# Fused residual add for the last output pair, and an earlier write of the 20-row remainder tile

A Trainium2 kernel in Tile, reviewed for correctness before it was run.

## The reference

~~~python
import numpy as np
import jax
import jax.numpy as jnp
def _softmax(x, axis=-1):
    return jax.nn.softmax(x, axis=axis)
def _gelu(x):
    return jax.nn.gelu(x, approximate=True)
def _silu(x):
    return jax.nn.silu(x)
def _sigmoid(x):
    return jax.nn.sigmoid(x)
def _layernorm(x, axis=-1, eps=1e-5):
    m = jnp.mean(x, axis=axis, keepdims=True)
    v = jnp.var(x, axis=axis, keepdims=True)
    return (x - m) / jnp.sqrt(v + eps)
def _scatter_add(tgt, idx, src, axis=0):
    return tgt.at[idx].add(src)
def _segment_sum(src, seg, n):
    return jax.ops.segment_sum(src, seg, n)
kernel_name = 'mk_adj_preln_d1_adj_1024_bb4573'
def setup_inputs(seed: int = 0):
    np.random.seed(seed)
    _w = jnp.asarray
    def _rec_inputs():
        import jax
        import jax.numpy as jnp
        _gk = jax.random.key(seed)
        x = -0.0002928 + 1 * jax.random.normal(jax.random.fold_in(_gk, 1), (2708, 1024), jnp.float32)
        _a = jax.random.bernoulli(jax.random.fold_in(_gk, 2), 0.0014771, (2708, 2708))
        _af = _a.astype(jnp.float32)
        adj = _af
        return x, adj
    x, adj = _rec_inputs()
    def _L0_gnn_setup():
        import jax, jax.numpy as jnp
        import numpy as np
        import math
        SENT_DIM = 1024
        N_SENT = 4096
        key = jax.random.key(seed)
        ks = jax.random.split(key, 8)
        D = SENT_DIM
        s = 1.0 / math.sqrt(D)
        return {'sent_embed': jax.random.normal(ks[0], (N_SENT, D), dtype=jnp.float32), 'adj_tensor': jax.random.randint(ks[1], (N_SENT, N_SENT), 0, 2).astype(jnp.float32), 'W_q': jax.random.uniform(ks[2], (D, D), jnp.float32, -s, s), 'b_q': jax.random.uniform(ks[3], (D,), jnp.float32, -s, s), 'W_k': jax.random.uniform(ks[4], (D, D), jnp.float32, -s, s), 'b_k': jax.random.uniform(ks[5], (D,), jnp.float32, -s, s), 'W_v': jax.random.uniform(ks[6], (D, D), jnp.float32, -s, s), 'b_v': jax.random.uniform(ks[7], (D,), jnp.float32, -s, s)}
    _L0_gnn_all = _L0_gnn_setup()
    _L0_gnn_in = {k: v for k, v in _L0_gnn_all.items() if k in ('W_q', 'b_q', 'W_k', 'b_k', 'W_v', 'b_v', )}
    del _L0_gnn_all
    return {
        "x": x,
        "adj": adj,
        "L0_gnn_W_q": _L0_gnn_in["W_q"],
        "L0_gnn_b_q": _L0_gnn_in["b_q"],
        "L0_gnn_W_k": _L0_gnn_in["W_k"],
        "L0_gnn_b_k": _L0_gnn_in["b_k"],
        "L0_gnn_W_v": _L0_gnn_in["W_v"],
        "L0_gnn_b_v": _L0_gnn_in["b_v"],
    }
def reference(x, adj, L0_gnn_W_q, L0_gnn_b_q, L0_gnn_W_k, L0_gnn_b_k, L0_gnn_W_v, L0_gnn_b_v):
    import jax
    import jax.numpy as jnp
    def _L0_gnn_ref(sent_embed, adj_tensor, W_q, b_q, W_k, b_k, W_v, b_v):
        import jax, jax.numpy as jnp
        import numpy as np
        import math
        SENT_DIM = 1024
        N_SENT = 4096
        q = sent_embed @ W_q.T + b_q
        k = sent_embed @ W_k.T + b_k
        v = sent_embed @ W_v.T + b_v
        scale = 1.0 / math.sqrt(sent_embed.shape[-1])
        z = scale * (q @ k.T)
        spare_z = z * adj_tensor
        spare_z = jnp.where(spare_z == 0.0, jnp.asarray(-10000.0, spare_z.dtype), spare_z)
        attn = jax.nn.softmax(spare_z, axis=1)
        out = attn @ v
        return jax.nn.relu(out)
    h = jnp.maximum(_layernorm(x, axis=-1), 0.0)
    x = x + _L0_gnn_ref(h, adj, L0_gnn_W_q, L0_gnn_b_q, L0_gnn_W_k, L0_gnn_b_k, L0_gnn_W_v, L0_gnn_b_v)
    return x
~~~

## The kernel before

This version passed the check below.

Parts that the change does not touch are left out, as marked.

~~~python
import math
from contextlib import ExitStack, nullcontext
import concourse.bass as bass
import concourse.tile as tile
from concourse import mybir
from concourse.masks import make_identity
from concourse._compat import with_exitstack
from concourse.expressions import smin
FT = mybir.dt.float32
U32 = mybir.dt.uint32
I32 = mybir.dt.int32
U16 = mybir.dt.uint16
AF = mybir.ActivationFunctionType
ALU = mybir.AluOpType
AX = mybir.AxisListType
P = 128
NB = 512
WQ = 1
EPS = 1e-5
MASKED = -10000.0
SLOTS = 16
PARTS = 4
RATE = 0.0014771
TW = 18
ROWS = 7
HIGH = 11
EMPTY = (10, 20)
EARLY = 11
NONE = 1e-30
FAR = 20.0
WIDE = 8
LIGHT = 4
ROOT = 32
BATCHES = ((0, 3), (4, 7), (8, 11), (12, 15), (16, 19), (20, 20), (21, 21))
def slot_counts(n, count):
    nodes = 2708
    pmf = [math.comb(nodes, k) * RATE**k * (1 - RATE) ** (nodes - k) for k in range(SLOTS + 1)]
    counts = []
    for t in range(count):
        k = 1
        while k < SLOTS:
            above = max(0.0, 1.0 - sum(pmf[: k + 1]))
            if n * above < 0.01 if t == 0 else n * above + 4 * math.sqrt(n * above * (1 - above)) <= t * P:
                break
# ... lines 45 to 60 left out
):
    nc = tc.nc
    N, D = x.shape
    DC = D // P
    NH = D // NB
    scale = 1.0 / math.sqrt(D)
    tiles = [(t, min(P, N - t)) for t in range(0, N, P)]
    NT = len(tiles)
    FULL = N // P
    REST = N - FULL * P
    assert REST
    K = slot_counts(EARLY * P, EARLY) + slot_counts(N - EARLY * P, FULL - EARLY) + [0]
    PW = N // PARTS
# ... lines 74 to 76 left out
    const = ctx.enter_context(tc.tile_pool(name="const", bufs=1, side="left"))
    dram = ctx.enter_context(tc.tile_pool(name="dram", bufs=1, space=bass.MemoryType.DRAM))
    psum = ctx.enter_context(tc.tile_pool(name="psum", bufs=4, space=bass.MemoryType.PSUM))
    h_dram = dram.tile([N, D], FT, name="h_dram")
    q_dram = dram.tile([EARLY * P, D], FT, name="q_dram")
    q_late = dram.tile([(FULL - EARLY) * P, D], FT, name="q_late")
    u_dram = dram.tile([FULL * P, D], FT, name="u_dram")
    m_dram = dram.tile([2, 2, P, 4, NB], FT, name="m_dram")
    tv_dram = dram.tile([4, P, 4, NB], FT, name="tv_dram")
    bp_dram = dram.tile([1, D], FT, name="bp_dram")
    parts = [(0, EARLY), (EARLY, NT)]
    tab_dram = [dram.tile([size, TW], FT, name=f"tab_dram{i}") for i, size in enumerate((EARLY * P, N - EARLY * P))]
    tail_dram = dram.tile([1, D], FT, name="tail_dram")
    ident = const.tile([P, P], FT, name="ident")
    make_identity(nc, ident)
    minus = const.tile([P, 4], FT, name="minus")
    nc.gpsimd.memset(minus, -0.5)
    ones = const.tile([P, P], FT, name="ones")
    nc.gpsimd.memset(ones, 1.0)
    before = const.tile([P, P], FT, name="before")
    nc.gpsimd.affine_select(before, ones, pattern=[[1, P]], compare_op=ALU.is_ge, fill=0.0,
                            base=-1, channel_multiplier=-1)
    bq_sb = const.tile([P, DC], FT, name="bq_sb")
    bk_sb = const.tile([P, DC], FT, name="bk_sb")
    bp_sb = const.tile([P, D], FT, name="bp_sb")
    bb_sb = const.tile([P, 1], FT, name="bb_sb")
    hsum = const.tile([P, D], FT, name="hsum")
    nc.gpsimd.memset(hsum, 0.0)
    keys = const.tile([P, NT, SLOTS], FT, name="keys")
    valid = keys
    nc.vector.memset(keys, 0.0)
    total = const.tile([P, NT], FT, name="total")
    nc.vector.memset(total, 0.0)
    tab = const.tile([P, NT, TW], FT, name="tab")
    ptab = tab
    deg = const.tile([P, NT], FT, name="deg")
    bad = const.tile([P, NT], FT, name="bad")
    cap = const.tile([P, NT], FT, name="cap")
    past = const.tile([P, NT], FT, name="past")
    zall = const.tile([P, NT, SLOTS], FT, name="zall")
    nc.vector.memset(zall, 1.0)
    some_edge = const.tile([P, NT], FT, name="some_edge")
    nc.vector.memset(some_edge, 1.0)
    for t in EMPTY + (NT - 1,):
        nc.vector.memset(some_edge[:, t:t + 1], 0.0)
    large = const.tile([P, 2], FT, name="large")
    pos_i = const.tile([P, NT], U32, name="pos_i")
    rows_i = const.tile([P, NT], I32, name="rows_i")
    nc.gpsimd.iota(rows_i, pattern=[[P, NT]], base=0, channel_multiplier=1)
    nc.vector.memset(tab, 0.0)
    nc.vector.tensor_copy(tab.bitcast(U32)[:, :, SLOTS:SLOTS + 1], rows_i.unsqueeze(2))
    nc.vector.tensor_copy(past, rows_i)
    nc.vector.tensor_scalar(past, past, float(N) - 0.5, float(SLOTS + 1), op0=ALU.is_gt, op1=ALU.mult)
    ND = SLOTS + 2
    down_i = const.tile([P, ND], I32, name="down_i")
    nc.gpsimd.iota(down_i, pattern=[[-1, ND]], base=SLOTS, channel_multiplier=0)
    down = const.tile([P, ND], FT, name="down")
    nc.vector.tensor_copy(down, down_i)
    t = 0
    while t < NT:
        e = t
        while e < NT and K[e] == K[t]:
            e += 1
        nc.vector.memset(cap[:, t:e], float(K[t]))
        t = e
    nc.gpsimd.affine_select(cap[:, NT - 2:NT - 1], cap[:, NT - 2:NT - 1], pattern=[[0, 1]], compare_op=ALU.is_ge,
                            fill=0.0, base=P - 2, channel_multiplier=-1)
    many = const.tile([P, 1], FT, name="many")
    flag = const.tile([P, 1], I32, name="flag")
    first_i = const.tile([P, PARTS, 8], I32, name="first_i")
    nc.gpsimd.iota(first_i, pattern=[[-PW, PARTS], [0, 8]], base=N, channel_multiplier=0)
    first = const.tile([P, PARTS, 8], FT, name="first")
    nc.vector.tensor_copy(first, first_i)
    ph = ExitStack()
    core = ph.enter_context(tc.tile_pool(name="core", bufs=1, side="right"))
    M = core.tile([P, 2, 2, 4, NB], FT, name="M")
    work = ph.enter_context(tc.tile_pool(name="work", bufs=3, side="right"))
    stat = ph.enter_context(tc.tile_pool(name="stat", bufs=4, side="right"))
    search = ExitStack()
    edge = search.enter_context(tc.tile_pool(name="edge", bufs=1, side="right"))
    adj_sb = []
    for i in range(3):
        adj_sb.append(edge.tile([P, PARTS, PW + 8], FT, name=f"adj{i}"))
        nc.vector.memset(adj_sb[i][:, :, PW:], 1.0)
    def row_tile(name):
        return work.tile([P, D], FT, tag="row", name=name, bufs=ROWS)
    def stats(group):
        G = len(group)
        mv = stat.tile([P, 4, 2], FT, tag="mv", name="mv")
# ... lines 166 to 168 left out
        for i, t in enumerate(group):
            t0, n = tiles[t]
            if EARLY + 4 <= t < EARLY + 7:
                xt = work.tile([P, D], FT, tag="q", name=f"x_{t}", bufs=4)
            elif t >= FULL - 1:
                xt = work.tile([P, D], FT, tag="hT", name=f"x_{t}", bufs=2)
# ... lines 175 to 182 left out
            st = stat.tile([P, NH, 6], FT, tag="st", name="st")
# ... lines 184 to 187 left out
    def moments(t):
        group, xs, mv = next(g for g in normed.values() if t in g[0])
        i = t - group[0]
        junk = work.tile([P, D], mybir.dt.uint8, tag="junk", name="junk_x", bufs=1)
# ... lines 192 to 194 left out
    def root(first):
        group, xs, mv = normed.pop(first)
        G = len(group)
        r = stat.tile([P, 5, 4], FT, tag="r", name="r")
# ... lines 199 to 273 left out
    def counted(t):
        a, n = loaded(t)
        sized = edge.tile([P, PARTS, PW], mybir.dt.uint8, tag="sized", name="sized")
        nc.scalar.activation(sized[:n], a[:n, :, :PW], AF.Abs, accum_out=total[:n, t:t + 1])
    def found(t):
        a, n = loaded(t)
        first_t = next(b[0] for b in BATCHES if b[0] <= t <= b[1])
        if t == first_t:
            seen.append(stat.tile([P, 4, PARTS, 8], U32, tag="at", name="at", bufs=2))
# ... lines 283 to 285 left out
    def listed(t):
        first_t, last_t = next(b for b in BATCHES if b[0] <= t <= b[1])
        G = last_t - first_t + 1
        n = tiles[t][1]
        at = seen[-1]
        if t == last_t:
            cand = stat.tile([P, 4, PARTS * 8], FT, tag="cand", name="cand", bufs=2)
# ... lines 293 to 297 left out
            for i in range(G):
                nc.vector.max(keys[:n, first_t + i, 0:8], cand[:n, i])
                nc.vector.match_replace(cand[:n, i], keys[:n, first_t + i, 0:8], cand[:n, i], 0.0)
                nc.vector.max(keys[:n, first_t + i, 8:16], cand[:n, i])
    def half_turned(xt, s):
        pt = psum.tile([P, 4, P], FT, tag="tp", name="pt")
# ... lines 304 to 307 left out
    def turned(xt, name):
        hT = work.tile([P, D], FT, tag="hT", name=f"T_{name}", bufs=2).rearrange("p (c q) -> p c q", q=P)
# ... lines 310 to 317 left out
    tp = low.enter_context(tc.tile_pool(name="tp", bufs=1, side="left", reuse_waits="tile"))
    wlow = tp.tile([P, DC, D], FT, name="wlow")
    T = wlow.rearrange("p (k a) (b w) -> p k (a b) w", a=2, b=2)
    H = DC // 2
# ... lines 322 to 328 left out
    with tc.tile_pool(name="w", bufs=1, side="left") as wp:
        nc.gpsimd.dma_start(bk_sb, bk)
        nc.gpsimd.dma_start(bq_sb, bq)
        wq_sb = [wlow[:, o] for o in range(H)] + [wp.tile([P, D], FT, name=f"wq{o}") for o in range(H, DC)]
        wk_sb = [wlow[:, H + o] for o in range(H)] + [wp.tile([P, D], FT, name=f"wk{o}") for o in range(H, DC)]
# ... lines 334 to 339 left out
        t1 = [work.tile([P, D], FT, tag="hT", name=f"t1_{k}", bufs=2) for k in range(2)]
# ... lines 341 to 349 left out
        def term(bank, i, a, b, first=False, only=range(H)):
            for o in only:
                mm = nc.tensor.matmul(bank, a_tile(o + H * a[0], a[1], i), b(o), start=first and o == 0,
                                      stop=(o == H - 1), skip_group_check=True)
            return mm
# ... lines 355 to 366 left out
        acc_b = work.tile([P, D], FT, tag="q", name="acc_b", bufs=4)
        bb = stat.tile([P, DC], FT, tag="bb", name="bb", bufs=1)
        part = stat.tile([P, 3], FT, tag="part", name="part", bufs=1)
        sq = stat.tile([P, DC], FT, tag="sq", name="sq", bufs=1)
        def squares(lo, hi):
            for o in range(lo, hi):
                junk = work.tile([P, D], mybir.dt.uint8, tag="junk", name="junk_w", bufs=1)
                nc.scalar.activation(junk, wq_sb[o], AF.Square, accum_out=sq[:, o:o + 1])
        X = [psum.tile([P, NB], FT, tag="acc", name=f"ps_x{i}") for i in range(H)]
        Y = [psum.tile([P, NB], FT, tag="tp", name=f"ps_y{i}") for i in range(H)]
# ... lines 377 to 419 left out
        Z = [psum.tile([P, NB], FT, tag="acc", name=f"ps_z{i}") for i in range(H)]
# ... lines 421 to 450 left out
        for i in range(H):
            if i == 1:
                for half in range(NH):
                    ps = psum.tile([P, NB], FT, tag="acc", name="ps_v")
# ... lines 455 to 461 left out
    half = low.enter_context(tc.tile_pool(name="half", bufs=1, side="left", reuse_waits="tile"))
    def small(name):
        return half.tile([P, NB], FT, tag="half", name=name, bufs=14)
    def gather(dst, src, t, w, n, skip=False):
        off = bass.IndirectOffsetOnAxis(ap=ptab.bitcast(U32)[:n, t, w:w + 1], axis=0)
        if skip:
# ... lines 468 to 471 left out
    FIRST = EARLY // 2
    def first_rows(n):
        rows_of[FIRST + n] = [row_tile(f"qr_{t}") for t in (EARLY + 2 * n, EARLY + 2 * n + 1)]
        for k, row in enumerate(rows_of[FIRST + n]):
            last = gather(row, h_dram[:, :], EARLY + 2 * n + k, SLOTS, P)
        return last
    def tiles_of(lo, hi):
# ... lines 479 to 490 left out
    def reload(lo, hi):
# ... lines 492 to 496 left out
        for load in loads:
            for put in puts[lo >= EARLY]:
                tc.add_manual_dep(load.ins, put.ins.name,
# ... lines 500 to 503 left out
    def counts(lo, hi):
        n = hi - lo
        s1, s2 = [work.tile([P, D], FT, tag="hT", name=name, bufs=2) for name in ("sort", "hot")]
        sorting[:] = s1, s2
        found = s1[:, 0:n * SLOTS].rearrange("p (t s) -> p t s", s=SLOTS)
        nc.vector.tensor_scalar(found, keys[:, lo:hi], 0.0, None, op0=ALU.is_gt)
        nc.vector.tensor_reduce(bad[:, lo:hi], found, AX.X, ALU.add)
        nc.vector.tensor_copy(tab[:, lo:hi, SLOTS + 1:SLOTS + 2], bad[:, lo:hi].unsqueeze(2))
        nc.vector.tensor_sub(deg[:, lo:hi], bad[:, lo:hi], past[:, lo:hi])
        nc.vector.tensor_scalar_max(deg[:, lo:hi], deg[:, lo:hi], -1.0)
        nc.vector.tensor_tensor(s2[:, 0:ND * n].rearrange("p (d t) -> p d t", d=ND),
                                deg[:, lo:hi].unsqueeze(1).to_broadcast([P, ND, n]),
                                down.unsqueeze(2).to_broadcast([P, ND, n]), op=ALU.is_equal)
        nc.vector.tensor_scalar(tab.bitcast(U32)[:, lo:hi, 0:SLOTS], keys[:, lo:hi], -1.0, float(N), op0=ALU.mult, op1=ALU.add)
    def sort(lo, hi):
        s1, s2 = sorting
        W = ND * (hi - lo)
        hot = s2[:, 0:W]
        ps_in = psum.tile([P, NB], FT, tag="tp", name="ps_in")
        nc.tensor.matmul(ps_in[:, :W], before, hot, start=True, stop=True)
        ps_all = psum.tile([P, NB], FT, tag="tp", name="ps_all")
# ... lines 525 to 527 left out
        run = s1[:, W:2 * W]
        nc.vector.tensor_tensor_scan(run, cnt, cnt, 0.0, op0=ALU.add, op1=ALU.max)
        nc.vector.tensor_sub(run, run, cnt)
        nc.vector.tensor_add(run, run, ps_in[:, :W])
# ... lines 532 to 534 left out
    def entered():
        with tc.issue_after(put(EARLY, NT).ins):
            late = reload(EARLY, NT)
        with tc.issue_after(late.ins):
            rows = first_rows(0)
# ... lines 540 to 567 left out
    def banks_for(row):
        return_ = []
        for h in range(NH):
            return_.append(psum.tile([P, NB], FT, tag="acc", name=f"ps{h}"))
# ... lines 572 to 583 left out
    ps = psum.tile([P, NB], FT, tag="tp", name="ps_b")
# ... lines 585 to 596 left out
    def searched():
        nc.vector.tensor_tensor(bad, bad, total, op=ALU.not_equal)
        search.close()
        att = ph.enter_context(tc.tile_pool(name="att", bufs=1, side="right", reuse_waits="tile"))
        for i in range(HIGH):
            slots.append(att.tile([P, D], FT, name=f"g{i}"))
# ... lines 603 to 605 left out
        for i in range(8, HIGH):
            nc.gpsimd.memset(slots[i], 0.0)
        assert len(adj_loads) == NT
        free.extend([M.rearrange("p i j (a c) w -> p i j a (c w)", a=2)[:, 0, 1, a, :] for a in range(2)] + slots[8:])
    def ts_of_wv(lo, hi):
# ... lines 611 to 621 left out
    outs = []
    def scatter(y, t, n):
        to = nc.gpsimd.indirect_dma_start(
            out=out, out_offset=bass.IndirectOffsetOnAxis(ap=ptab.bitcast(U32)[:n, t, SLOTS:SLOTS + 1], axis=0),
            in_=y[:n], in_offset=None)
        for other in outs:
# ... lines 628 to 632 left out
    def fetch(t):
# ... lines 634 to 636 left out
        tq[t] = work.tile([P, D], FT, tag="hT", name=f"pq_{t}", bufs=2)
        if t < EARLY:
            got = gather(tq[t], q_dram[:, :], t, SLOTS, P)
            if t == order[0]:
                first_q.append(got)
        else:
            nc.gpsimd.dma_start(tq[t], q_late[(t - EARLY) * P:(t - EARLY + 1) * P, :])
    def fill():
        while wanted and free:
            t, s = wanted.pop(0)
            g = free.pop(0)
            with tc.issue_after(first_q[0].ins) if first_q else nullcontext():
                gather(g, h_dram[:, :], t, s, P, skip=True)
            g_of[t].append(g)
    def chained(step):
        with tc.issue_after(chain[-1].ins):
            chain.append(step())
    def scores(t, then):
        k = K[t]
        at[t] = list(range(k))
        for s in range(k):
            fill()
            junk = work.tile([P, D], mybir.dt.uint8, tag="junk", name="junk2", bufs=1)
# ... lines 660 to 672 left out
        w = stat.tile([P, SLOTS + 1], FT, tag="w", name=f"w_{t}")
# ... lines 674 to 676 left out
    def weights(t):
# ... lines 678 to 680 left out
        m = stat.tile([P, 4], FT, tag="m", name=f"m_{t}")
        coef = stat.tile([P, SLOTS], FT, tag="coef", name="coef")
        u = row_tile(f"u_{t}")
        if t in EMPTY:
# ... lines 685 to 688 left out
            nc.vector.tensor_add(w[:, 1:1 + k], w[:, 1:1 + k], coef[:, :k])
            nc.vector.tensor_reduce(m[:, 0:1], w[:, 0:1 + k], AX.X, ALU.max, negate=True)
            nc.scalar.activation(w[:, 0:1 + k], w[:, 0:1 + k], AF.Exp, bias=m[:, 0:1], accum_out=m[:, 1:2])
            nc.vector.scalar_tensor_tensor(m[:, 2:3], w[:, 0:1], float(N - 1 - k), m[:, 1:2], op0=ALU.mult, op1=ALU.add)
# ... lines 693 to 719 left out
    def attention(order):
# ... lines 721 to 724 left out
        with tc.issue_after(chain[-1].ins):
            for lo, hi in parts:
                nc.vector.tensor_scalar(valid[:, lo:hi], ptab.bitcast(U32)[:, lo:hi, 0:SLOTS], float(N) - 0.5, NONE,
                                        op0=ALU.is_lt, op1=ALU.max)
        free.extend(slots[:8])
        fill()
# ... lines 731 to 734 left out
        for i, t in enumerate(order):
            nxt = after[i]
            ahead = nxt is not None and K[t] + K[nxt] <= HIGH + 1
            part = scores(nxt, after[i + 1]) if nxt is not None else iter(())
            if ahead:
# ... lines 740 to 754 left out
    def near(t):
        return t == alone or any(t in unit[1:] for unit in units[:now[0] + 3] if unit[0] == "o")
    def advance(us):
        spent[0] -= us
# ... lines 759 to 768 left out
    def opened(n):
        if n not in banks_of:
            return
        X, Z = banks_of[n]
        ops = ops_of[n][0]
        add_block(X, ops["a11"], M[:, 0, 0])
        Y = psum.tile([P, NB], FT, tag="acc", name="psy")
        nc.scalar.copy(Y, X)
        products.append(add_block(Z, ops["s1"], T[:, 0]))
        p5 = small("p5")
        nc.scalar.copy(p5, Z)
        opened_of[n] = Y, p5
    def between(n):
        if n == FIRST - 1:
            single["first"] = one_started(single["banks"], single[0])
        elif n == len(units) - 1:
            single["first"] = one_started(single["banks"], single["turned"][:, 0:4, :])
        else:
            opened(n + 1)
    def one_started(banks, a):
        X, Z = banks
# ... lines 790 to 793 left out
    def multiply(n, results, after):
        X, Z = banks_of.pop(n)
        ops = ops_of.pop(n)[0]
        Y, p5 = opened_of.pop(n)
        after(0)
        after(1)
        products.append(add_block(Y, ops["s2"], T[:, 1]))
        u2 = small("u2")
        nc.scalar.copy(u2, Y)
        after(2)
        add_block(X, ops["a12"], M[:, 1, 0])
        results[0](X)
        after(3)
        add_block(Z, ops["s4"], M[:, 1, 1])
        results[2](Z, u2)
        after(4)
        products.append(add_block(Y, ops["s3"], T[:, 2]))
        results[1](Y, p5)
        after(5)
        between(n)
        add_block(Y, ops["a22"], T[:, 3])
        results[3](Y)
        if n == FIRST - 1:
            single_query()
            opened(n + 1)
        after(6)
    lo, hi = slice(0, NB), slice(NB, D)
    def q_results(ta, tb):
        qa = work.tile([P, D], FT, tag="q", name=f"q_{ta}", bufs=4)
        qb = work.tile([P, D], FT, tag="q", name=f"q_{tb}", bufs=4)
        def store(q, t):
            dst = q_dram[t * P:(t + 1) * P, :] if t < EARLY else q_late[(t - EARLY) * P:(t - EARLY + 1) * P, :]
            (nc.scalar if t < 4 else nc.sync).dma_start(dst, q)
            formed.add(t)
        def c11(X):
            nc.scalar.copy(qa[:, lo], X)
        def c22(Y, p5):
            behind.append(nc.vector.tensor_add(qb[:, hi], Y, p5))
        def c12(Z, u2):
            behind.append(nc.vector.tensor_add(qa[:, hi], Z, u2))
            if ta >= EARLY:
                store(qa, ta)
        def c21(Y):
            nc.scalar.copy(qb[:, lo], Y)
            if ta < EARLY:
                store(qa, ta)
            store(qb, tb)
        return c11, c22, c12, c21
    def add_x(y, t, n=P):
        off = bass.IndirectOffsetOnAxis(ap=ptab.bitcast(U32)[:n, t, SLOTS:SLOTS + 1], axis=0)
        return nc.gpsimd.indirect_dma_start(out=y[:n], out_offset=None, in_=x, in_offset=off, compute_op=ALU.add)
    def o_results(ta, tb):
        ya = work.tile([P, D], FT, tag="q", name=f"y_{ta}", bufs=4)
        yb = work.tile([P, D], FT, tag="q", name=f"y_{tb}", bufs=4)
        def c11(X):
            nc.scalar.activation(ya[:, lo], X, AF.Relu)
        def c22(Y, p5):
            nc.vector.tensor_add(p5, Y, p5)
            nc.scalar.activation(yb[:, hi], p5, AF.Relu)
        def c12(Z, u2):
            nc.vector.tensor_add(u2, Z, u2)
            nc.scalar.activation(ya[:, hi], u2, AF.Relu)
            if ta == NT - 2:
                nc.sync.dma_start(tail_dram, ya[P - 1:, :])
            send(add_x(ya, ta))
            sent.append((ya, ta))
        def c21(Y):
            nc.scalar.activation(yb[:, lo], Y, AF.Relu)
            send(add_x(yb, tb))
            sent.append((yb, tb))
        return c11, c22, c12, c21
    sent = []
    def send(behind):
        while sent:
            y, t = sent.pop(0)
            with tc.issue_after(behind.ins):
                scatter(y, t, P)
    def tail(t):
        n = tiles[t][1]
        y = work.tile([P, D], FT, tag="q", name=f"y_{t}", bufs=4)
        nc.sync.dma_start(y[:n], tail_dram.to_broadcast([n, D]))
        add_x(y, t, n)
        scatter(y, t, n)
    def of_wv(i, j):
        return wv[j][:, i * 4:(i + 1) * 4, :]
    q_pairs = [(t, t + 1) for t in range(0, EARLY - 1, 2)] + [(t, t + 1) for t in range(EARLY, FULL, 2)]
    o_pairs = [(order[i], order[i + 1]) for i in range(0, FULL - 1, 2)]
    alone = order[-1]
    units = [("q",) + p for p in q_pairs] + [("o",) + p for p in o_pairs]
    def load_rows(unit):
        kind, *pair = unit
        rows = []
        for t in pair:
            if t in held:
                rows.append(held.pop(t))
                continue
            rows.append(row_tile(f"{kind}r_{t}"))
            if kind == "q":
                gather(rows[-1], h_dram[:, :], t, SLOTS, P)
            else:
                assert t in done, (t, done)
                nc.sync.dma_start(rows[-1], u_dram[t * P:(t + 1) * P, :])
        return rows
# ... lines 897 to 899 left out
    def all_rows():
        for h in range(NH):
            ps_h = psum.tile([P, NB], FT, tag="tp", name="ps_h")
# ... lines 903 to 911 left out
    def single_query():
        X, Z = single["banks"]
        q = work.tile([P, D], FT, tag="q", name="q_single", bufs=4)
# ... lines 915 to 929 left out
    for n, unit in enumerate(units):
        kind, ta, tb = unit
        now[0] = n
        if n == FIRST:
            ordered.close()
            ordered.enter_context(tc.manual_schedule(engines={mybir.EngineType.DVE}))
            nc.sync.dma_start(bp_dram, bp_sb[0:1, :])
        share = (20.0 if kind == "q" else 19.0) / 7
        nxt = units[n + 1] if n + 1 < len(units) else None
        results = (q_results if kind == "q" else o_results)(ta, tb)
        def after(i):
            if (n, i) in steps_ahead:
                follow(steps_ahead[n, i])
            if (n, i) == (3, 2):
                counts(EARLY, NT)
            if (n, i) == (3, 3):
                with tc.issue_after(products[-1].ins):
                    placed.append(sort(EARLY, NT))
                entered()
            if (n, i) in ((4, 1), (4, 2)):
# ... lines 950 to 952 left out
            if (n, i) == (FIRST - 1, 6):
                chain.append(behind[-1])
                next(stream)
            if (n, i) >= (FIRST, 1):
                advance(share)
            if nxt is not None:
                if n == FIRST - 1 and i in (0, 2):
                    single_turned(i // 2)
                if i == (3 if n in (0, FIRST - 1) else 0):
                    ops_of[n + 1] = blocks(*rows_of[n + 1], nc.gpsimd if n + 1 < FIRST - 1 else None)
                    if n != FIRST - 1:
                        ops_of[n + 1][1]()
                if n != FIRST - 1 and i == (4 if n == 0 else 2):
                    ops_of[n + 1][2]()
                    rows_of.pop(n + 1)
                    if n == last_q - 1:
                        all_rows()
                if i == 3:
                    if n == FIRST - 1:
                        single["banks"] = banks_for(bp_sb)
                    else:
                        banks_of[n + 1] = banks_for(bp_sb)
                if i == 4 and n + 2 < FIRST:
                    natural_rows(n + 2)
                if i == (2 if n == FIRST else 4) and n + 2 >= FIRST and n + 2 < len(units) and n + 2 not in rows_of:
                    while units[n + 2][0] == "o" and not done.issuperset(units[n + 2][1:]):
                        advance(1.0)
                    rows_of[n + 2] = load_rows(units[n + 2])
            if (n, i) in steps_at:
                follow(steps_at[n, i])
            if (n, i) == (3, 4):
                searched()
            if nxt is None and i == 1:
                while alone not in done:
                    advance(1.0)
                r, = load_rows(("o", alone))
                single["turned"] = turned(r, "alone")
            if nxt is None and i == 3:
                single["banks"] = banks_for(bp_sb)
            if n == last_q - 1 and i == 4:
                nc.sync.dma_start(bp_sb, bv.to_broadcast([P, D]))
                nc.vector.tensor_sub(bp_sb[:, NB:], bp_sb[:, NB:], bp_sb[:, :NB])
            for k, at in enumerate(((0, 0), (0, 1), (0, 3), (0, 4), (0, 5), (0, 6), (1, 2))):
                if (n - last_q, i) == at:
                    place, src = ((M[:, 0, 0], of_wv(0, 0)), (T[:, 0], tv_dram[0]), (T[:, 1], tv_dram[1]),
                                  (M[:, 1, 0], of_wv(1, 0)), (M[:, 1, 1], of_wv(1, 1)), (T[:, 2], tv_dram[2]),
                                  (T[:, 3], tv_dram[3]))[k]
                    nc.sync.dma_start(place, src)
        multiply(n, results, after)
    ordered.close()
    zs = work.tile([P, D], FT, tag="hT", name="zs", bufs=2)
    z1, z2 = zs[:, 0:NT * SLOTS], zs[:, NT * SLOTS:2 * NT * SLOTS]
    flat = zall.rearrange("p t s -> p (t s)")
    with tc.issue_after(chain[-1].ins):
        nc.vector.scalar_tensor_tensor(z1, flat, 0.0, valid.rearrange("p t s -> p (t s)"), op0=ALU.is_equal, op1=ALU.mult)
        nc.vector.tensor_mul(z2, flat, flat)
        nc.vector.scalar_tensor_tensor(z1, z2, FAR * FAR, z1, op0=ALU.is_gt, op1=ALU.add)
        nc.vector.tensor_reduce(many, z1, AX.X, ALU.add)
        nc.vector.scalar_tensor_tensor(some_edge, ptab[:, :, SLOTS + 1], 0.0, some_edge, op0=ALU.is_equal, op1=ALU.mult)
        nc.vector.tensor_tensor(cap, ptab[:, :, SLOTS + 1], cap, op=ALU.is_gt)
        nc.vector.tensor_add(cap, cap, some_edge)
        nc.vector.tensor_add(cap, cap, bad)
        nc.vector.tensor_add(cap[:, 0:2], cap[:, 0:2], large)
        nc.vector.tensor_reduce(deg[:, 0:1], cap, AX.X, ALU.add)
        nc.vector.tensor_add(many, many, deg[:, 0:1])
    ps_f = psum.tile([P, NB], FT, tag="tp", name="ps_f")
    nc.tensor.matmul(ps_f[:, 0:1], ones, many, start=True, stop=True)
    nc.vector.tensor_copy(flag, ps_f[:, 0:1])
    half_i = stat.tile([P, NH], U32, tag="half_i", name="half_i", bufs=1)
    for h in range(NH):
        with tc.issue_after(chain[-1].ins):
            nc.vector.tensor_scalar(half_i[:, h:h + 1], ptab.bitcast(U32)[:, alone, SLOTS:SLOTS + 1], float(NH), float(h),
                                    op0=ALU.mult, op1=ALU.add)
    def scatter_half(h, cols):
        to = nc.gpsimd.indirect_dma_start(
            out=out.rearrange("n (h w) -> (n h) w", h=NH),
            out_offset=bass.IndirectOffsetOnAxis(ap=half_i[:, h:h + 1], axis=0), in_=y[:, cols], in_offset=None)
        for other in outs:
            tc.declare_no_dep(to.ins, other.ins, reason="rows of a permutation")
        outs.append(to)
    y = work.tile([P, D], FT, tag="q", name="y_alone", bufs=4)
    send(gather(y, x, alone, SLOTS, P))
    tail(NT - 1)
    uT, (X, Z), p1 = single["turned"], single["banks"], single["first"]
    add_block(Z, uT[:, 0:4, :], T[:, 0])
    add_block(Z, uT[:, 4:8, :], M[:, 1, 1])
    nc.vector.tensor_add(p1, Z, p1)
    nc.vector.scalar_tensor_tensor(y[:, hi], p1, 0.0, y[:, hi], op0=ALU.max, op1=ALU.add)
    scatter_half(1, hi)
    add_block(X, uT[:, 4:8, :], M[:, 1, 0])
    nc.vector.scalar_tensor_tensor(y[:, lo], X, 0.0, y[:, lo], op0=ALU.max, op1=ALU.add)
    scatter_half(0, lo)
    ph.close()
    low.close()
    some = nc.values_load(flag[0:1, 0:1])
    with tc.If(some > 0):
        with tc.tile_pool(name="mgen", bufs=1, side="right") as mgen:
            weights_q, weights_k = [], []
            for o in range(DC):
                weights_q.append(mgen.tile([P, D], FT, name=f"gq{o}"))
                nc.sync.dma_start(weights_q[o], wq_rows[o * P:(o + 1) * P, :])
                weights_k.append(mgen.tile([P, D], FT, name=f"gk{o}"))
                nc.sync.dma_start(weights_k[o], wk_rows[o * P:(o + 1) * P, :])
            for c in range(DC):
                mrow = mgen.tile([P, D], FT, tag="mrow", name="g_mrow", bufs=2)
                for h in range(NH):
                    ps = psum.tile([P, NB], FT, tag="acc", name="g_pm")
                    for o in range(DC):
                        nc.tensor.matmul(ps, weights_q[o].rearrange("o (p c) -> o c p", c=DC)[:, c, :],
                                         weights_k[o][:, h * NB:(h + 1) * NB], start=(o == 0), stop=(o == DC - 1))
                    pw = P // NH
                    nc.scalar.activation(mrow.rearrange("q (c p) -> q c p", c=DC)[:, :, h * pw:(h + 1) * pw],
                                         ps.rearrange("q (p c) -> q c p", c=DC), AF.Copy, scale=scale)
                nc.sync.dma_start(m_dram[c // 4, :, :, c % 4, :].rearrange("j p w -> p j w"),
                                  mrow.rearrange("p (j w) -> p j w", j=2))
        with tc.tile_pool(name="big", bufs=1, side="right") as big, tc.tile_pool(
            name="gen", bufs=1, side="right"
        ) as gen:
            hT = big.tile([P, DC, N], FT, name="hT_all")
            wv_sb = [big.tile([P, DC, NB], FT, name=f"wv{h}") for h in range(NH)]
            for h in range(NH):
                nc.sync.dma_start(wv_sb[h], wv[h])
            c_sb = big.tile([P, D], FT, name="c_all")
            acc_c = gen.tile([P, D], FT, tag="s", name="g_acc")
            for o in range(DC):
                wt = gen.tile([P, D], FT, tag="ht", name="g_w")
# ... lines 1079 to 1083 left out
            for h in range(NH):
                ps = psum.tile([P, NB], FT, tag="acc", name="g_c")
# ... lines 1086 to 1089 left out
            bv_sb = big.tile([P, D], FT, name="bv_all")
# ... lines 1091 to 1093 left out
            for t, (t0, n) in enumerate(tiles):
                ht = gen.tile([P, D], FT, tag="ht", name="g_h")
                nc.sync.dma_start(ht[:n], h_dram[t0:t0 + n, :])
                for s in range(DC // 4):
                    pt = psum.tile([P, 4, P], FT, tag="tp", name="g_pt")
# ... lines 1099 to 1102 left out
            with tc.For_i(0, NT) as i:
                r0 = nc.snap(smin(i * P, N - P))
                rows = bass.ds(r0, P)
                ht = gen.tile([P, D], FT, tag="ht", name="g_hr")
                nc.sync.dma_start(ht, h_dram[rows, :])
                qT = gen.tile([P, DC, P], FT, tag="qT", name="g_qT")
                for k in range(DC):
                    pt = psum.tile([P, 4, P], FT, tag="tp", name="g_ph")
                    nc.tensor.transpose(pt[:, 0, :], ht[:, k * P:(k + 1) * P], ident)
                    nc.vector.tensor_copy(qT[:, k, :], pt[:, 0, :])
                q = gen.tile([P, D + 1], FT, tag="q", name="g_q")
                junk = gen.tile([P, D], FT, tag="junk", name="g_junk")
# ... lines 1115 to 1117 left out
                aq = [psum.tile([P, NB], FT, tag="acc", name=f"g_q{h}") for h in range(NH)]
                for c in range(DC):
                    mc = gen.tile([P, D], FT, tag="ht", name="g_m")
# ... lines 1121 to 1125 left out
                for h in range(NH):
                    cols = slice(h * NB, (h + 1) * NB)
                    nc.vector.tensor_add(q[:, cols], aq[h], bp_sb[:, cols])
                xr = gen.tile([P, D], FT, tag="xr", name="g_x")
                nc.sync.dma_start(xr, x[rows, :])
                s_ = gen.tile([P, N], FT, tag="s", name="g_s")
                nc.sync.dma_start(s_, adj[rows, :])
                m = gen.tile([P, 4], FT, tag="m", name="g_m")
                qT = gen.tile([P, DC, P], FT, tag="qT", name="g_qT")
                for k in range(DC):
                    pt = psum.tile([P, 4, P], FT, tag="tp", name="g_pq")
                    nc.tensor.transpose(pt[:, 0, :], q[:, k * P:(k + 1) * P], ident)
                    nc.vector.tensor_copy(qT[:, k, :], pt[:, 0, :])
                for b0 in range(0, N, NB):
                    w = min(NB, N - b0)
                    ps = psum.tile([P, NB], FT, tag="acc", name="g_ps")
# ... lines 1142 to 1145 left out
                    pen = gen.tile([P, NB], FT, tag="pen", name="g_pen")
                    nc.vector.tensor_scalar(pen[:, :w], sb, 0.0, MASKED, op0=ALU.is_equal, op1=ALU.mult)
                    nc.vector.tensor_add(sb, sb, pen[:, :w])
                nc.vector.tensor_reduce(m[:, 1:2], s_, AX.X, ALU.max, negate=True)
                nc.scalar.activation(s_, s_, AF.Exp, bias=m[:, 1:2], accum_out=m[:, 2:3])
                nc.vector.reciprocal(m[:, 3:4], m[:, 2:3])
                pT = gen.tile([P, NT, P], FT, tag="pT", name="g_pT")
                for kc, (k0, kn) in enumerate(tiles):
                    pt = psum.tile([P, 4, P], FT, tag="tp", name="g_pp")
                    nc.tensor.transpose(pt[:kn, 0, :], s_[:, k0:k0 + kn], ident)
                    nc.vector.tensor_copy(pT[:kn, kc, :], pt[:kn, 0, :])
                au = [psum.tile([P, NB], FT, tag="acc", name=f"g_u{h}") for h in range(NH)]
                for kc, (k0, kn) in enumerate(tiles):
                    hk = gen.tile([P, D], FT, tag="ht", name="g_hk")
                    nc.sync.dma_start(hk[:kn], h_dram[k0:k0 + kn, :])
                    for h in range(NH):
                        nc.tensor.matmul(au[h], pT[:kn, kc, :], hk[:kn, h * NB:(h + 1) * NB],
                                         start=(kc == 0), stop=(kc == NT - 1))
                u = gen.tile([P, D + 1], FT, tag="q", name="g_uu")
                for h in range(NH):
                    nc.vector.tensor_copy(u[:, h * NB:(h + 1) * NB], au[h])
                for k in range(DC):
                    pt = psum.tile([P, 4, P], FT, tag="tp", name="g_pu")
                    nc.tensor.transpose(pt[:, 0, :], u[:, k * P:(k + 1) * P], ident)
                    nc.vector.tensor_copy(qT[:, k, :], pt[:, 0, :])
                y = gen.tile([P, D], FT, tag="junk", name="g_y")
                for h in range(NH):
                    cols = slice(h * NB, (h + 1) * NB)
                    ps = psum.tile([P, NB], FT, tag="acc", name="g_po")
                    for c in range(DC):
                        nc.tensor.matmul(ps, qT[:, c, :], wv_sb[h][:, c, :], start=(c == 0), stop=(c == DC - 1))
                    nc.vector.scalar_tensor_tensor(y[:, cols], ps, m[:, 3:4], bv_sb[:, cols], op0=ALU.mult, op1=ALU.add)
                nc.vector.scalar_tensor_tensor(y, y, 0.0, xr, op0=ALU.max, op1=ALU.add)
                nc.sync.dma_start(out[rows, :], y)
def _layouts(inputs):
    import numpy as np
    def weight(w, cols):
        w = np.asarray(w).T
        d, e = w.shape
        return w.reshape(d // P, P, e // cols, cols).transpose(2, 1, 0, 3)
    def column(b):
        return np.asarray(b).reshape(-1, P).T
# ... lines 1188 to 1198 left out
def kernel(**inputs):
# ... lines 1200 to 1206 left out
    for name, a in _layouts(inputs).items():
        a = _np.ascontiguousarray(a)
        arrays[f"in_{name}_dram"] = a
        args.append(nc.dram_tensor(f"in_{name}_dram", a.shape, _mybir.dt.from_np(a.dtype), kind="ExternalInput").ap())
    out = nc.dram_tensor("out_0_dram", inputs["x"].shape, FT, kind="ExternalOutput").ap()
# ... lines 1212 to 1216 left out
~~~

## The change

The change shortens the end of the kernel. For the last pair of output tiles, the rows of `x` are gathered into the output tiles before the products finish. VectorE then applies ReLU and the residual add in one instruction per half, and each tile is scattered at once instead of going through an accumulating gather. The remainder tile, whose rows all copy the last row of tile `NT - 2`, is written one unit after that tile's output exists instead of at the very end.

~~~diff
--- before.py
+++ after.py
@@ -844,8 +844,10 @@
         return nc.gpsimd.indirect_dma_start(out=y[:n], out_offset=None, in_=x, in_offset=off, compute_op=ALU.add)
     def o_results(ta, tb):
         ya = work.tile([P, D], FT, tag="q", name=f"y_{ta}", bufs=4)
         yb = work.tile([P, D], FT, tag="q", name=f"y_{tb}", bufs=4)
+        if (ta, tb) == o_pairs[-1]:
+            return ends(ya, ta, yb, tb)
         def c11(X):
             nc.scalar.activation(ya[:, lo], X, AF.Relu)
         def c22(Y, p5):
             nc.vector.tensor_add(p5, Y, p5)
@@ -860,8 +862,26 @@
         def c21(Y):
             nc.scalar.activation(yb[:, lo], Y, AF.Relu)
             send(add_x(yb, tb))
             sent.append((yb, tb))
+        return c11, c22, c12, c21
+    def ends(ya, ta, yb, tb):
+        send(gather(ya, x, ta, SLOTS, P))
+        gather(yb, x, tb, SLOTS, P)
+        def joined_x(y, cols, a):
+            nc.vector.scalar_tensor_tensor(y[:, cols], a, 0.0, y[:, cols], op0=ALU.max, op1=ALU.add)
+        def c11(X):
+            joined_x(ya, lo, X)
+        def c22(Y, p5):
+            nc.vector.tensor_add(p5, Y, p5)
+            joined_x(yb, hi, p5)
+        def c12(Z, u2):
+            nc.vector.tensor_add(u2, Z, u2)
+            joined_x(ya, hi, u2)
+            scatter(ya, ta, P)
+        def c21(Y):
+            joined_x(yb, lo, Y)
+            scatter(yb, tb, P)
         return c11, c22, c12, c21
     sent = []
     def send(behind):
         while sent:
@@ -981,8 +1001,10 @@
             if (n, i) in steps_at:
                 follow(steps_at[n, i])
             if (n, i) == (3, 4):
                 searched()
+            if i == 3 and NT - 2 in units[n - 1][1:] and kind == "o":
+                tail(NT - 1)
             if nxt is None and i == 1:
                 while alone not in done:
                     advance(1.0)
                 r, = load_rows(("o", alone))
@@ -1031,9 +1053,8 @@
             tc.declare_no_dep(to.ins, other.ins, reason="rows of a permutation")
         outs.append(to)
     y = work.tile([P, D], FT, tag="q", name="y_alone", bufs=4)
     send(gather(y, x, alone, SLOTS, P))
-    tail(NT - 1)
     uT, (X, Z), p1 = single["turned"], single["banks"], single["first"]
     add_block(Z, uT[:, 0:4, :], T[:, 0])
     add_block(Z, uT[:, 4:8, :], M[:, 1, 1])
     nc.vector.tensor_add(p1, Z, p1)
~~~

## The check

The check is the build for the chip, then a run in the instruction-level simulator with its race detector on. The run must end, and the outputs must be finite and agree with the reference within bounds. The ways it can end:

A. it passes
B. a data race: two accesses to the same memory (SBUF, PSUM or DRAM) that nothing orders, a PSUM bank conflict among them
C. a semaphore race: a wait that different increments can meet, or an increment or clear that is not ordered with a wait and can change what the wait sees
D. deadlock or hang: instructions wait on each other for ever, whether the build finds the cycle, the simulator stops, or the run times out
E. NaN or inf turns up in an output or on the way
F. wrong values: finite, but they differ from the reference by more than the check allows
G. a read of memory that was never written or still holds another tile's data, or an access out of bounds
H. the build refuses the kernel: no space, an operand or instruction that the hardware rules do not allow, or a check of the builder such as low-precision accumulation
I. the chip stops the program with an error

## The review, before the run

**When `tail` runs (least trusted).** The new call is `if i == 3 and NT - 2 in units[n - 1][1:] and kind == "o": tail(NT - 1)`.

- N is 2708, so FULL = 21, REST = 20, NT = 22 and `NT - 2` = 20.
- The query pairs are (0,1) to (8,9), then `range(EARLY, FULL, 2)` = 11, 13, 15, 17, 19. The last query unit is therefore `units[9] = ("q", 19, 20)`, and `units[10]` is the first "o" unit.
- `kind` is unpacked from `unit`, which is `units[n]`. It says nothing about the kind of `units[n - 1]`.
- At n = 0, `units[-1]` is the last unit, but `kind` is "q", so nothing fires.
- At n = 10, i = 3, the previous unit's tiles are (19, 20) and `kind` is "o". The condition holds, so `tail(21)` is traced here.
- It fires again one unit after the "o" unit that holds tile 20, which is the intended call.

**`tail_dram`.** Its only writer is `if ta == NT - 2: nc.sync.dma_start(tail_dram, ya[P - 1:, :])`, in `c12` of the "o" unit that holds tile 20. That unit is number 10 or later. Even if it is unit 10, `multiply` calls `after(3)` before `results[2](Z, u2)`.

So the first `tail` issues `nc.sync.dma_start(y[:n], tail_dram.to_broadcast([n, D]))` before any write of `tail_dram` in program order. Tile has no producer to order this read after. It can only make the later write wait for the read. The DRAM tile has only NaN fill. `add_x` would add `x` to that, and `scatter` would send 20 rows of it to `out`. The old code called `tail` once, after every unit, so it was safe.

**Double scatter.** The two calls scatter the same 20 rows through `ptab[:n, 21, SLOTS]`. Scatters are declared free of dependences on each other as "rows of a permutation", which is no longer true for this pair. The Trainium skill's DMA page says two DMAs on one queue are not ordered in their writes. Reuse of the "q" slots may order the two indirectly, so this is a second suspicion that comes after the first.

**Slots of tag "q", 4 buffers.**
- In unit 10 the order of first writes is ya, y_21, yb, and then the next unit's ya. The tail tile is scattered at once, and ya is scattered in `c21`.
- In the last unit, the gathers of ya and yb take the slots of the unit before the previous one.
- The pending yb is flushed by `send(gather(ya, ...))`.
- A tail in the last unit could take the previous ya, and `y_alone` the previous yb. No cycle of slots was found.

**`sent` bookkeeping.** `ends` empties the list at its start and scatters directly. The later `send(gather(y, x, alone, ...))` finds nothing left, and no tile is dropped or sent twice.

**`ends` arithmetic.** `scalar_tensor_tensor(y, a, 0.0, y, max, add)` computes relu(a) + x, the same value as the old ReLU plus accumulating gather. X and Y are each the only PSUM input of their instruction. For p5 and u2, both SBUF inputs start at partition 0. The halves are disjoint, and each scatter follows both halves of its tile in program order. Tile orders gather, VectorE and scatter on ya and yb.

**Names and shapes.** `ends`, `o_pairs`, `lo` and `hi` are bound before the first call. The indices and the 20-partition slice match the earlier use. The final pair must not contain tile 20, or `ends` would skip the `tail_dram` store. The order is not shown.

The first fault is the early read of `tail_dram`. It may be reported as an unwritten read or as the NaN that read brings in.

Chances: A 4%, B 7%, C 1%, D 4%, E 29%, F 2%, G 46%, H 6%, I 1%.

Forecast: G

## The result

The version produced NaN or inf.

~~~text
NonfiniteError: tail_dram_72 has 20480 nan elements, 100%
~~~

## The repair

A later version passed the same check. Against the failing version:

~~~diff
--- before.py
+++ after.py
@@ -996,19 +996,19 @@
                     natural_rows(n + 2)
                 if i == (2 if n == FIRST else 4) and n + 2 >= FIRST and n + 2 < len(units) and n + 2 not in rows_of:
                     while units[n + 2][0] == "o" and not done.issuperset(units[n + 2][1:]):
                         advance(1.0)
                     rows_of[n + 2] = load_rows(units[n + 2])
             if (n, i) in steps_at:
                 follow(steps_at[n, i])
             if (n, i) == (3, 4):
                 searched()
-            if i == 3 and NT - 2 in units[n - 1][1:] and kind == "o":
+            if i == 3 and units[n - 1][0] == "o" and NT - 2 in units[n - 1][1:]:
                 tail(NT - 1)
             if nxt is None and i == 1:
                 while alone not in done:
                     advance(1.0)
                 r, = load_rows(("o", alone))
                 single["turned"] = turned(r, "alone")
             if nxt is None and i == 3:
                 single["banks"] = banks_for(bp_sb)
             if n == last_q - 1 and i == 4:
~~~

## Why

**The fault.** The new call site tests two different units:

`if i == 3 and NT - 2 in units[n - 1][1:] and kind == "o":`

The tile test looks at `units[n - 1]`. The name `kind` comes from `kind, ta, tb = unit`, which is unit `n`. The condition therefore asks whether the previous pair holds tile 20 and the current unit is an output unit. The value of `tail` depends on the previous unit being an output unit.

The counts come from the code. With N = 2708, FULL is 21 and NT is 22, so `NT - 2` is 20. `q_pairs` has (0,1) to (8,9), five pairs, then (11,12) to (19,20), five more. The units 0 to 9 are "q" units, and `units[9]` is `("q", 19, 20)`. Unit 10 is the first "o" unit. At n = 10, i = 3 both tests hold, and `tail(NT - 1)` is traced.

Its first DMA is `nc.sync.dma_start(y[:n], tail_dram.to_broadcast([n, D]))`. The only writer of `tail_dram` shown is in `c12` of `o_results`, under `if ta == NT - 2:`. That belongs to an output unit, so it is in unit 10 or later. Even in unit 10, `multiply` calls `after(3)` before `results[2](Z, u2)`. The read precedes that write in code order. No producer exists for it to wait on, and the later write can only be held behind it.

The message agrees. `tail_dram` has 1 × 1024 elements, yet 20480 are reported, which is 20 × 1024. That is the shape of the broadcast read for the 20-row remainder tile. "100%" fits a row of which no part had been written.

**The repair.** One line changes: `units[n - 1][0] == "o"` replaces `kind == "o"`. Both tests now concern the same unit. The call at n = 10 goes away, and the one left is traced a unit after the `c12` that stores the row. Tile then sees a write followed by a read and orders them. This cures the fault and does not hide it. It also leaves a single scatter of those 20 rows.

At n = 0, `units[-1]` is the last unit, an output unit, and the new test no longer excludes it. This is harmless only if the last pair does not hold tile 20. The passing run supports that: with tile 20 in the last pair, `ends` would skip the store to `tail_dram`.

**Not involved.** `ends`, its dispatch in `o_results` and the gathers of `x` are unchanged in the later, passing version. Deleting the final `tail(NT - 1)` is also kept.

**Not settled.** `order` is not printed, so the unit that holds tile 20 is unknown. The message names no instruction; the tie to the n = 10 call rests on the element count and the code order. Whether the duplicate scatter would have been reported as a race was not run.

## On a chip

The early read would return whatever HBM held, and a scatter would send that plus `x` to 20 rows of `out`, since nothing in the code shown writes `tail_dram` sooner. The second `tail` scatters the right values to the same rows, so the final output might still be right. That depends on the order of the two scatters, and the Trainium skill's page "DMA: Bandwidth & Descriptors" says that sharing a queue does not order two DMAs' writes; no chip run is shown.

## The review in hindsight

The review named the cause and chose another letter. The deciding step was to check which unit each half of the condition speaks of: `kind` "says nothing about the kind of `units[n - 1]`". It also counted the query pairs to find (19, 20) just before the first output unit, and placed `after(3)` before `results[2](Z, u2)`.

The letter went wrong at "It may be reported as an unwritten read or as the NaN that read brings in", with G put above E. The review itself spoke of "NaN fill" and did not follow it through. `tail_dram` is allocated once, under its own name, with `bufs=1`, and the code shows no earlier tile in its place. The bytes that this read finds, once the build accepts it, are the fill, and the run reported it as nonfinite elements of the source operand.

The remark on the double scatter went a little beyond the print. The phrase "rows of a permutation" is shown in `scatter_half`, while the loop body in `scatter` is left out. The forecast did not rest on it.

## What to carry to other kernels

When a step moves from the end of a kernel into a loop with a condition, list every trip on which the condition holds, and check that each name in it refers to the trip meant. A test on `n - 1` beside a variable of trip `n` deserves counting at the boundary between two kinds of work, and at n = 0, where the index wraps. On its own, Tile orders a read only behind writes traced before it, so a moved reader must still come after its writer in code order. When a message gives an element count, compare it with the shape of the access: here 20 × 1024 pointed to the broadcast read.
